# A change to a kernel

A Trainium2 kernel in Tile for eight cores. Each change is traced through the code before it is run; then its result is given, and at the end why.

## The inputs

From the reference program:

~~~python
kernel_name = 'mk_seq_postln_d1_jaxref_r8_bf8921'
_drawn_inputs = setup_float32
def setup_float32(seed: int=0):
    np.random.seed(seed)
    _w = jnp.asarray
    def _L0_attn_setup():
        import jax, jax.numpy as jnp
        import numpy as np
        DIM = 128
        HEADS = 16
        DIM_HEAD = 64
        key = jax.random.key(0)
        ks = jax.random.split(key, 6)
        inner = HEADS * DIM_HEAD
        s = lambda fan_in: 1.0 / np.sqrt(fan_in)
        return {'x': jax.random.normal(ks[0], (4, 512, DIM), dtype=jnp.float32), 'W_qkv': jax.random.normal(ks[1], (DIM, inner * 3), dtype=jnp.float32) * s(DIM), 'W_f': jax.random.normal(ks[2], (DIM_HEAD, DIM_HEAD), dtype=jnp.float32) * s(DIM_HEAD), 'b_f': jax.random.normal(ks[3], (DIM_HEAD,), dtype=jnp.float32) * 0.01, 'W_out': jax.random.normal(ks[4], (inner, DIM), dtype=jnp.float32) * s(inner), 'b_out': jax.random.normal(ks[5], (DIM,), dtype=jnp.float32) * 0.01}
    _L0_attn_in = _L0_attn_setup()
    def _L0_ffn_setup():
        import jax, jax.numpy as jnp
        import numpy as np
        NUM_EXPERTS = 8
        TOP_K = 2
        key = jax.random.key(0)
        ks = jax.random.split(key, 6)
        B, S, D, F = (2, 256, 128, 512)
        E = NUM_EXPERTS
        sd = 1.0 / np.sqrt(D)
        sf = 1.0 / np.sqrt(F)
        return {'x': jax.random.normal(ks[0], (B, S, D), dtype=jnp.float32), 'gate_w': jax.random.normal(ks[1], (E, D), dtype=jnp.float32) * sd, 'w1': jax.random.uniform(ks[2], (F, E, D), dtype=jnp.float32, minval=-sd, maxval=sd), 'b1': jax.random.uniform(ks[3], (E, F), dtype=jnp.float32, minval=-sd, maxval=sd), 'w2': jax.random.uniform(ks[4], (D, E, F), dtype=jnp.float32, minval=-sf, maxval=sf), 'b2': jax.random.uniform(ks[5], (E, D), dtype=jnp.float32, minval=-sf, maxval=sf)}
    _L0_ffn_in = _L0_ffn_setup()
    _d = {'L0_attn_x': _L0_attn_in['x'], 'L0_attn_W_qkv': _L0_attn_in['W_qkv'], 'L0_attn_W_f': _L0_attn_in['W_f'], 'L0_attn_b_f': _L0_attn_in['b_f'], 'L0_attn_W_out': _L0_attn_in['W_out'], 'L0_attn_b_out': _L0_attn_in['b_out'], 'L0_ffn_gate_w': _L0_ffn_in['gate_w'], 'L0_ffn_w1': _L0_ffn_in['w1'], 'L0_ffn_b1': _L0_ffn_in['b1'], 'L0_ffn_w2': _L0_ffn_in['w2'], 'L0_ffn_b2': _L0_ffn_in['b2']}
    _x0 = _d['L0_attn_x']
    _d['L0_attn_x'] = jax.random.normal(jax.random.fold_in(jax.random.key(0), 1), (8, 512, 128), dtype=_x0.dtype)
    del _x0
    return _d
def setup_float32(seed=0):
    import zlib
    import numpy as np
    out = dict(_drawn_inputs(seed))
    spreads = {}
    factors = {'L0_attn_b_f': 8.0, 'L0_attn_b_out': 4.464, 'L0_ffn_b1': 7.025, 'L0_ffn_b2': 4.959}
    for name, (base, spread) in spreads.items():
        noise = np.random.default_rng([zlib.crc32(name.encode()), seed]).standard_normal(out[name].shape)
        drawn = base * np.exp(spread * noise) if base else spread * noise
        out[name] = jnp.asarray(drawn.astype(out[name].dtype))
    for name, factor in factors.items():
        out[name] = (out[name] * factor).astype(out[name].dtype)
    return out
def setup_inputs():
    return {k: jnp.asarray(v).astype(jnp.bfloat16) for k, v in setup_float32(0).items()}
~~~

## The kernel

This version passes the check below.

~~~python
import concourse.bass as bass
from concourse import mybir
from concourse.masks import make_identity
from collections import deque
from contextlib import ExitStack
F32 = mybir.dt.float32
BF = mybir.dt.bfloat16
A = mybir.ActivationFunctionType
ALU = mybir.AluOpType
AX = mybir.AxisListType
def input_shard_spec():
    return {"L0_attn_x": (("core_a", "core_b", "hbm"), None, None)}
def kernel(tc, ins, outs):
    nc = tc.nc
    x = ins["L0_attn_x"]
    wqkv = ins["L0_attn_W_qkv"]
    wf = ins["L0_attn_W_f"]
    bfv = ins["L0_attn_b_f"]
    wo = ins["L0_attn_W_out"]
    bo = ins["L0_attn_b_out"]
    gw = ins["L0_ffn_gate_w"]
    w1 = ins["L0_ffn_w1"]
    b1 = ins["L0_ffn_b1"]
    w2 = ins["L0_ffn_w2"]
    b2 = ins["L0_ffn_b2"]
    out = outs[0]
    ET = mybir.EngineType
    with ExitStack() as st:
        cp = st.enter_context(tc.sbuf_pool(name="const", bufs=1))
        wk = st.enter_context(tc.sbuf_pool(name="work", bufs=3))
        sm = st.enter_context(tc.sbuf_pool(name="small", bufs=2))
        pp = st.enter_context(tc.psum_pool(name="pp", bufs=1))
        bankA = [pp.tile([128, 1024], F32, name=f"ba{i}") for i in range(2)]
        bankB = [pp.tile([128, 512], F32, name=f"bb{i}") for i in range(4)]
        ring = {"a": 0, "b": 0}
        def C(shape, dt, name):
            return cp.tile(shape, dt, name=name)
        def PA():
            ring["a"] += 1
            return bankA[(ring["a"] - 1) % 2]
        def PB():
            ring["b"] += 1
            return bankB[(ring["b"] - 1) % 4]
        def T16(p, n):
            return p[:].bitcast(BF)[:, 0:n * 128].rearrange("p (t c) -> p t c", t=n)
        xtm = C([128, 4, 128], BF, "xtm")
        xT = C([128, 4, 128], BF, "xT")
        xTn = C([128, 4, 128], BF, "xTn")
        wqkT = C([128, 16, 128], BF, "wqkT")
        wf2 = C([128, 64], BF, "wf2")
        w1n = C([128, 4, 8, 128], BF, "w1n")
        w1s = C([128, 8, 4, 128], BF, "w1s")
        wv = C([128, 1024], BF, "wv")
        wos = C([128, 8, 128], BF, "wos")
        w2T = C([128, 32, 128], BF, "w2T")
        w1T = C([128, 4096], BF, "w1T")
        brep = C([128, 128], BF, "brep")
        nb = C([128, 64], BF, "nb")
        bx = C([128, 2], F32, "bx")
        b512 = C([128, 1], F32, "b512")
        borep = C([128, 128], BF, "borep")
        b2p = C([128, 128], BF, "b2p")
        bgp = C([128, 128], BF, "bgp")
        bgs = C([128, 128], BF, "bgs")
        gwT = C([128, 8], BF, "gwT")
        cst = C([128, 128], BF, "cst")
        ones = C([128, 1], BF, "ones")
        ident = C([128, 128], BF, "ident")
        warm = C([128, 8], F32, "warm")
        wrm = C([128, 128], BF, "wrm")
        sel = C([128, 2], F32, "sel")
        mh = C([128, 4], F32, "mh")
        rec = C([128, 64], BF, "rec")
        kvT = C([128, 8, 128], BF, "kvT")
        x1m = C([128, 4, 129], BF, "x1m")
        gatep = C([128, 4, 128], BF, "gatep")
        wqf = C([128, 2048], BF, "wqf")
        kp = C([128, 4, 1024], BF, "kp")
        qp = C([128, 8, 512], BF, "qp")
        qs = C([128, 8, 512], BF, "qs")
        Kd = C([128, 8, 2], BF, "Kd")
        gt = C([128, 1024], BF, "gt")
        rn = C([128, 64], F32, "rn")
        M = C([128, 8, 128], BF, "M")
        x1T = C([128, 4, 128], BF, "x1T")
        acc = C([128, 4, 128], F32, "acc")
        accb = C([128, 4, 128], F32, "accb")
        gate = C([128, 4, 8], F32, "gate")
        of = C([128, 4, 128], BF, "of")
        every = [C([64, 8, 2, 128], BF, f"every{h}") for h in range(4)]
        ms = st.enter_context(ExitStack())
        ms.enter_context(tc.manual_schedule(engines={ET.PE, ET.Activation, ET.DVE, ET.Pool, ET.SP}))
        nc.sync.dma_start(out=wqkT[:, 8:16, :], in_=wqkv[:, 1024:2048], transpose=True)
        nc.scalar.dma_start(out=wf2[:], in_=wf[:, :].unsqueeze(0).broadcast_to([2, 64, 64]))
        nc.scalar.dma_start(out=xtm[:], in_=x[0].rearrange("(p t) c -> p t c", t=4))
        nc.vector.memset(warm[:], 0.0)
        nc.scalar.activation(warm[:], warm[:], A.Gelu_apprx_tanh)
        nc.vector.memset(wrm[:], 0.0)
        nc.vector.memset(cst[:], 1.0 / 128)
        nc.vector.memset(ones[:], 1.0)
        nc.vector.memset(bgp[:], 0.0)
        nc.vector.memset(bgs[:], 0.0)
        nc.vector.memset(b2p[:], 0.0)
        nc.gpsimd.dma_start(out=brep[:], in_=bfv[:].unsqueeze(0).unsqueeze(0).broadcast_to([128, 2, 64]))
        make_identity(nc, ident[:])
        nc.gpsimd.dma_start(out=bgp[0:32, :], in_=b1[:, :].rearrange("e (t f) -> (e t) f", f=128))
        nc.gpsimd.dma_start(out=bgp[32:40, :], in_=gw[:, :])
        nc.gpsimd.dma_start(out=borep[:], in_=bo[:].unsqueeze(0).broadcast_to([128, 128]))
        nc.gpsimd.dma_start(out=b2p[0:8, :], in_=b2[:, :])
        nc.sync.dma_start(out=wqkT[:, 0:8, :], in_=wqkv[:, 0:1024], transpose=True)
        w1r = w1[:, :, :].rearrange("(t p) e d -> p t e d", p=128)
        for h in range(2):
            nc.sync.dma_start(out=w1n[:, :, 4 * h:4 * h + 4, :], in_=w1r[:, :, 4 * h:4 * h + 4, :])
        nc.sync.dma_start(out=wv[:], in_=wqkv[:, 2048:3072])
        nc.sync.dma_start(out=wos[:], in_=wo[:, :].rearrange("(j p) c -> p j c", p=128))
        nc.vector.memset(sel[:], 0.0)
        nc.vector.memset(sel[0:64, 0:1], 1.0)
        nc.vector.memset(sel[64:128, 1:2], 1.0)
        nc.vector.memset(mh[:], -0.5)
        nc.vector.memset(kvT[:], 0.0)
        nc.vector.memset(x1m[:], 1.0)
        nc.vector.memset(gatep[:], 0.0)
        pw = bankB[3]
        for i in range(27):
            nc.tensor.matmul(pw[:, 0:128], wrm[:], wrm[:], start=True, stop=True)
        wqf4 = wqf[:].rearrange("p (g j r d) -> p g r j d", g=2, r=2, d=64)
        def fold(g, dst):
            for b in range(8):
                for r in range(2):
                    rs = slice(64 * r, 64 * r + 64)
                    nc.tensor.matmul(dst[r][:, b * 64:(b + 1) * 64], wqkT[rs, g * 8 + b, :], wf2[rs, :], start=True, stop=True)
        pfk = [bankB[0], bankB[1]]
        fold(1, pfk)
        pbc = bankB[3]
        nc.tensor.matmul(pbc[:, 0:1], brep[:], cst[:, 0:1], start=True, stop=True)
        nc.vector.tensor_scalar(nb[:], brep[:, 0:64], -1.0, None, ALU.mult)
        pxt = T16(bankB[2], 4)
        for t in range(4):
            nc.tensor.transpose(pxt[:, t], xtm[:, t], ident[:])
        pfk4 = [p[:].rearrange("p (j d) -> p j d", j=8) for p in pfk]
        nc.scalar.activation(wqf4[:, 1, 0, 0:4], pfk4[0][:, 0:4], A.Copy)
        nc.scalar.activation(wqf4[:, 1, 0, 4:8], pfk4[0][:, 4:8], A.Copy)
        nc.vector.tensor_copy(wqf4[:, 1, 1, 0:4], pfk4[1][:, 0:4])
        for t in range(4):
            nc.tensor.matmul(pbc[:, 1:2], xtm[:, t], ones[:], start=(t == 0), stop=(t == 3))
        nc.vector.tensor_copy(bx[:], pbc[:, 0:2])
        bcol, xcol = bx[:, 0:1], bx[:, 1:2]
        nc.vector.tensor_copy(xT[:], pxt)
        nc.vector.tensor_copy(wqf4[:, 1, 1, 4:8], pfk4[1][:, 4:8])
        for m in range(2):
            nc.gpsimd.tensor_copy(
                xTn[:, 2 * m:2 * m + 2].rearrange("p o (r q) -> p o r q", r=2),
                xT[:, 2 * m:2 * m + 2].rearrange("p r (q o) -> p o r q", o=2))
        xT2 = xTn[:].rearrange("p t n -> p (t n)")
        nc.gpsimd.tensor_copy(bgs[0:32, :], bgp[0:32, :])
        nc.gpsimd.tensor_tensor(bgs[32:40, 1:128], bgp[32:40, 0:127], bgp[32:40, 127:128].broadcast_to([8, 127]), ALU.subtract)
        for i in range(4):
            nc.tensor.matmul(bankA[1][:, 0:128], wrm[:], wrm[:], start=True, stop=True)
        pfq = bankA[0]
        fold(0, [pfq[:, 0:512], pfq[:, 512:1024]])
        pfq4 = pfq[:].rearrange("p (r j d) -> p r j d", r=2, d=64)
        for hj in range(2):
            nc.scalar.activation(wqf4[:, 0, :, 4 * hj:4 * hj + 4], pfq4[:, :, 4 * hj:4 * hj + 4], A.Copy)
        nb8 = nb[:].unsqueeze(1).broadcast_to([128, 8, 64])
        def ksum(g, t):
            for j in range(4 * g, 4 * g + 4):
                nc.tensor.matmul(pks[:, 4 * j + t:4 * j + t + 1], kp[:, t, j * 128:(j + 1) * 128], ones[:], start=True, stop=True)
        def GT(g, *ts):
            for t in ts:
                nc.tensor.matmul(pG[g][:, 0:512], xtm[:, t], kp[:, t, g * 512:(g + 1) * 512], start=(t == 0), stop=(t == 3))
        def gt_ev(g):
            nc.vector.scalar_tensor_tensor(
                gt[:, g * 512:(g + 1) * 512].rearrange("p (h d) -> p h d", h=8), brep[:, 0:64].unsqueeze(1).broadcast_to([128, 8, 64]), xcol,
                pG[g][:].rearrange("p (h d) -> p h d", h=8), ALU.mult, ALU.add)
        def kq_k(i, b):
            g, t = divmod(i, 4)
            pk = bankB[b]
            nc.tensor.matmul(pk[:], xT[:, t], wqf[:, 1024 + g * 512:1024 + (g + 1) * 512], start=True, stop=True)
            nc.vector.tensor_tensor(
                kp[:, t, g * 512:(g + 1) * 512].rearrange("p (h d) -> p h d", h=8),
                pk[:].rearrange("p (h d) -> p h d", h=8), nb8, ALU.max)
        def kq_q(i):
            pq = bankA[(i + 1) % 2]
            for j in (2 * i, 2 * i + 1):
                nc.tensor.matmul(pq[:, 512 * (j % 2):512 * (j % 2) + 512], wqf[:, j * 128:(j + 1) * 128], xT2, start=True, stop=True)
            nc.scalar.activation(qp[:, 2 * i:2 * i + 2].rearrange("p j n -> p (j n)"), pq[:], A.Relu, bias=bcol)
        def dummy(n):
            for i in range(n):
                nc.tensor.matmul(bankA[1][:, 0:128], wrm[:], wrm[:], start=True, stop=True)
        pG = [bankB[3], bankB[1]]
        kq_k(0, 0)
        kq_k(1, 2)
        kq_k(2, 1)
        kq_q(0)
        kq_k(3, 0)
        kq_q(1)
        pbg = T16(bankB[3], 1)[:, 0]
        nc.tensor.transpose(pbg, bgs[:], ident[:])
        nc.vector.tensor_copy(w1s[:, :, :, 0:1].rearrange("p e t o -> p (e t o)"), pbg[:, 0:32])
        nc.vector.tensor_copy(gwT[:], pbg[:, 32:40])
        kq_k(4, 2)
        kq_k(5, 1)
        kq_q(2)
        GT(0, 0, 1)
        kq_k(6, 0)
        GT(0, 2)
        kq_k(7, 2)
        GT(0, 3)
        gt_ev(0)
        kq_q(3)
        pks = bankB[0][:, 0:32]
        for t in range(4):
            ksum(0, t)
        GT(1, 0, 1)
        for t in range(4):
            ksum(1, t)
        GT(1, 2, 3)
        w2f = w2[:, :, :].rearrange("d e f -> d (e f)")
        for q in range(4):
            e0_, e1_ = 2 * q, 2 * q + 2
            nc.gpsimd.tensor_tensor(
                w1s[:, e0_:e1_, :, 1:128].rearrange("p e t d -> p t e d"),
                w1n[:, :, e0_:e1_, 0:127],
                w1n[:, :, e0_:e1_, 127:128].broadcast_to([128, 4, 2, 127]),
                ALU.subtract,
            )
            nc.sync.dma_start(
                out=w1T[:, q * 1024:(q + 1) * 1024].rearrange("p (b f) -> p b f", f=128),
                in_=w1s[:, e0_:e1_].rearrange("p e t d -> p (e t d)"),
                transpose=True,
            )
            if q < 2:
                nc.sync.dma_start(out=w2T[:, q * 16:(q + 1) * 16, :], in_=w2f[:, q * 2048:(q + 1) * 2048], transpose=True)
        nc.vector.tensor_scalar(b512[:], bcol, 512.0, None, ALU.mult)
        ks1 = C([128, 8], F32, "ks1")
        nc.vector.reduce_sum(ks1[:], pks.rearrange("p (j t) -> p j t", t=4), axis=AX.X)
        nc.vector.scalar_tensor_tensor(
            Kd[:], ks1[:].unsqueeze(2).broadcast_to([128, 8, 2]), b512[:, 0:1],
            sel[:].unsqueeze(1).broadcast_to([128, 8, 2]), ALU.add, ALU.mult)
        ring["b"] = 2
        pkv = {}
        def kv_mm(g):
            pkv[g] = PB()
            for j in range(4):
                jj = 4 * g + j
                nc.tensor.matmul(pkv[g][:, j * 128:(j + 1) * 128], wv[:, jj * 128:(jj + 1) * 128], gt[:, jj * 128:(jj + 1) * 128], start=True, stop=True)
        def kv_ev(g):
            p3 = pkv[g][:].rearrange("p (j d) -> p j d", j=4)
            sl = slice(4 * g, 4 * g + 4)
            nc.scalar.activation(kvT[0:64, sl, 0:64], p3[0:64, :, 0:64], A.Copy)
            if g == 0:
                nc.scalar.activation(kvT[64:128, sl, 64:128], p3[64:128, :, 64:128], A.Copy)
            else:
                nc.vector.tensor_copy(kvT[64:128, sl, 64:128], p3[64:128, :, 64:128])
        Mf = M[:].rearrange("p j c -> p (j c)")
        def M_mm(g):
            p = bankA[g]
            for j in range(4):
                jj = 4 * g + j
                nc.tensor.matmul(p[:, j * 128:(j + 1) * 128], kvT[:, jj], wos[:, jj], start=True, stop=True)
            nc.scalar.activation(Mf[:, g * 512:(g + 1) * 512], p[:, 0:512], A.Copy)
        def norm(ts):
            n0, n1 = 16 * ts[0], 16 * ts[-1] + 16
            pn = PB()
            for t in ts:
                for j in range(8):
                    c = 16 * t - n0 + 2 * j
                    nc.tensor.matmul(pn[:, c:c + 2], qp[:, j, t * 128:(t + 1) * 128], Kd[:, j], start=True, stop=True)
            def ev():
                nc.vector.tensor_scalar_add(rn[:, n0:n1], pn[:, 0:n1 - n0], 1e-6)
                with nc.allow_low_precision(reason="bf16 matmul operand"):
                    nc.vector.reciprocal(rec[:, n0:n1], rn[:, n0:n1])
            return ev
        pf = [None] * 4
        def bcast(t):
            p = T16(PB(), 8)
            for j in range(8):
                for r in range(2):
                    c = t * 16 + 2 * j + r
                    nc.tensor.transpose(p[64 * r:64 * r + 64, j], rec[:, c:c + 1].broadcast_to([128, 64]), ident[:])
            tok = slice(t * 128, (t + 1) * 128)
            return lambda: nc.vector.tensor_tensor(qs[:, :, tok], qp[:, :, t * 128:(t + 1) * 128], p, ALU.mult)
        def final(t):
            p = PA() if t < 2 else PB()
            o = p[:, 0:128]
            pf[t] = o
            nc.tensor.matmul(o, xT2[:, t * 128:(t + 1) * 128], ident[:], start=True, stop=False)
            nc.tensor.matmul(o, cst[:], borep[:], start=False, stop=False)
            for j in range(8):
                nc.tensor.matmul(o, qs[:, j, t * 128:(t + 1) * 128], M[:, j], start=False, stop=(j == 7))
        mvs = {}
        def bn(key, src):
            bst = sm.tile([128, 6], F32, name="bst")
            nc.vector.bn_stats(bst[:], src)
            mvs[key] = bst
        def agg(key):
            agg1(key)
            agg2(key)
        def agg1(key):
            bst = mvs.pop(key)
            mvs[key] = mv = sm.tile([128, 2], F32, name="mv")
            nc.vector.bn_aggr(mv[:], bst[:])
        def agg2(key):
            mv = mvs.pop(key)
            rstd = sm.tile([128, 1], F32, name="rstd")
            ve = sm.tile([128, 1], F32, name="ve")
            nc.vector.tensor_scalar_add(ve[:], mv[:, 1:2], 1e-5)
            nc.gpsimd.tensor_tensor(rstd[:], ve[:], mh[:, 0:1], ALU.pow)
            mvs[key] = (mv, rstd)
        def stats(key, src):
            bn(key, src)
            agg(key)
        def apply1(t):
            mv, rstd = mvs.pop(("a", t))
            nc.vector.tensor_scalar(x1m[:, t, 1:129], pf[t], mv[:, 0:1], rstd[:, 0:1], ALU.subtract, ALU.mult)
        pts = {}
        def trP(t):
            pts[t] = pt = T16(PB(), 1)[:, 0]
            nc.tensor.transpose(pt, x1m[:, t, 0:128], ident[:])
        def trC(t):
            nc.vector.tensor_copy(x1T[:, t], pts.pop(t))
        def tr(t):
            trP(t)
            trC(t)
        kv_mm(0)
        kv_ev(0)
        n0 = norm([0])
        gt_ev(1)
        n0()
        n1 = norm([1, 2, 3])
        kv_mm(1)
        kv_ev(1)
        n1()
        m0 = bcast(0)
        M_mm(0)
        M_mm(1)
        m0()
        bcast(1)()
        ring["a"] = 0
        final(0)
        bn(("a", 0), pf[0])
        m2 = bcast(2)
        final(1)
        agg(("a", 0))
        m2()
        m3 = bcast(3)
        apply1(0)
        bn(("a", 1), pf[1])
        trP(0)
        agg1(("a", 1))
        trC(0)
        agg2(("a", 1))
        final(2)
        m3()
        rt = {}
        def logits(hf):
            rt[hf] = pl = PB()
            for tt in range(2):
                nc.tensor.matmul(pl[:, tt * 8:(tt + 1) * 8], x1T[:, 2 * hf + tt], gwT[:], start=True, stop=True)
        def router(hf):
            ts = slice(2 * hf, 2 * hf + 2)
            S = [128, 2, 8]
            mx, z, mk, th, den, dr, ex = (sm.tile(S, F32, name=n) for n in ("mx", "z", "mk", "th", "den", "dr", "ex"))
            sme = sm.tile([128, 2], F32, name="sme")
            smr = sm.tile([128, 2], F32, name="smr")
            pl3 = rt[hf][:, 0:16].rearrange("p (t e) -> p t e", t=2)
            def s0():
                for tt in range(2):
                    nc.vector.max(mx[:, tt], pl3[:, tt])
            def s1():
                nc.vector.tensor_tensor(z[:], pl3, mx[:, :, 0:1].broadcast_to(S), ALU.subtract)
                nc.vector.tensor_tensor(mk[:], pl3, mx[:, :, 1:2].broadcast_to(S), ALU.is_ge)
                nc.scalar.activation(th[:], z[:], A.Tanh, scale=0.5)
            def s2():
                nc.vector.tensor_scalar(den[:], th[:], -1.0, 1.0, ALU.mult, ALU.add)
            def s3():
                nc.vector.reciprocal(dr[:], den[:])
            def s4():
                nc.vector.scalar_tensor_tensor(ex[:], th[:], 1.0, dr[:], ALU.add, ALU.mult)
            def s5():
                nc.vector.reduce_sum(sme[:], ex[:], axis=AX.X)
            def s6():
                nc.vector.reciprocal(smr[:], sme[:])
            def s7():
                for tt in range(2):
                    nc.vector.scalar_tensor_tensor(gate[:, 2 * hf + tt], ex[:, tt], smr[:, tt:tt + 1], mk[:, tt], ALU.mult, ALU.mult)
                nc.gpsimd.tensor_copy(gatep[:, ts, 0:8], gate[:, ts])
            return [s0, s1, s2, s3, s4, s5, s6, s7]
        gTs = C([128, 4, 128], BF, "gTs")
        b2s = {}
        pgts = {}
        def b2T(hf):
            pgts[hf] = pgt = T16(PB(), 2)
            for tt in range(2):
                nc.tensor.transpose(pgt[:, tt], gatep[:, 2 * hf + tt], ident[:])
        def b2C(hf):
            nc.vector.tensor_copy(gTs[:, 2 * hf:2 * hf + 2], pgts.pop(hf))
        def b2M(*ts):
            p = PB()
            for i, t in enumerate(ts):
                nc.tensor.matmul(p[:, 128 * i:128 * i + 128], gTs[:, t], b2p[:], start=True, stop=True)
            nc.scalar.activation(accb[:, ts[0]:ts[-1] + 1].rearrange("p t c -> p (t c)"), p[:, 0:128 * len(ts)], A.Copy)
        outv = out[:, :, :].rearrange("b (q o m r) c -> q b m o (r c)", o=2, m=2, r=2)
        hs_, hTs, ys = {}, {}, {}
        def H(s):
            t, ep = divmod(s, 4)
            p = PA()
            for r in range(2):
                for ft in range(4):
                    i = (2 * ep + r) * 4 + ft
                    nc.tensor.matmul(p[:, (r * 4 + ft) * 128:(r * 4 + ft + 1) * 128], w1T[:, i * 128:(i + 1) * 128], x1T[:, t], start=True, stop=True)
            hs_[s] = p
        def G(s):
            hT = wk.tile([128, 8, 128], BF, name="hT")
            nc.scalar.activation(hT[:].rearrange("p f n -> p (f n)"), hs_.pop(s)[:], A.Gelu_apprx_tanh)
            hTs[s] = hT
        def Y(s):
            t, ep = divmod(s, 4)
            hT = hTs.pop(s)
            y = PB()
            ys[s] = [y[:, 0:128], y[:, 128:256] if s < 15 else PB()[:, 0:128]]
            for r in range(2):
                for ft in range(4):
                    nc.tensor.matmul(ys[s][r], hT[:, r * 4 + ft, :], w2T[:, (2 * ep + r) * 4 + ft, :], start=(ft == 0), stop=(ft == 3))
        fill = deque()
        def filler():
            for _ in range(2 if len(fill) > 4 else 1):
                if fill:
                    fill.popleft()()
        first_b = {0: 6, 1: 1, 2: 5, 3: 1}
        def AC(s):
            t, ep = divmod(s, 4)
            y = ys.pop(s)
            for r in range(2):
                e = 2 * ep + r
                in1 = a_ = acc[:, t]
                if e == 0:
                    in1 = x1m[:, t, 1:129]
                elif e == first_b[t] or (e > first_b[t] and e % 2 and t > 0):
                    in1 = a_ = accb[:, t]
                nc.vector.scalar_tensor_tensor(a_, y[r], gate[:, t, e:e + 1], in1, ALU.mult, ALU.add)
                filler()
        def merge(eng, t):
            eng.tensor_tensor(acc[:, t], acc[:, t], accb[:, t], ALU.add)
        def ln2_steps(t):
            key = ("b", t)
            st_ = {}
            def ag():
                bst = mvs[key]
                st_["mv"] = mv = sm.tile([128, 2], F32, name="mv")
                nc.vector.bn_aggr(mv[:], bst[:])
            def pw_():
                mv = st_["mv"]
                rstd = sm.tile([128, 1], F32, name="rstd")
                ve = sm.tile([128, 1], F32, name="ve")
                (nc.vector if t == 3 else nc.gpsimd).tensor_scalar(ve[:], mv[:, 1:2], 1e-5, None, ALU.add)
                nc.gpsimd.tensor_tensor(rstd[:], ve[:], mh[:, 0:1], ALU.pow)
                mvs[key] = (mv, rstd)
            def ap():
                LN2(t)
                send(t)
            if t < 3:
                none = lambda: None
                return [lambda: merge(nc.gpsimd, t), none] + [none] * 2 * (t == 2) + [lambda: bn(key, acc[:, t]), ag, pw_, none, none, none, ap]
            return [lambda: merge(nc.vector, t), lambda: bn(key, acc[:, t]), ag, pw_, ap]
        def LN2(t):
            mv, rstd = mvs.pop(("b", t))
            eng = nc.gpsimd if t == 2 else nc.vector
            eng.tensor_scalar(of[:, t], acc[:, t], mv[:, 0:1], rstd[:, 0:1], ALU.subtract, ALU.mult)
        H(0)
        G(0)
        final(3)
        apply1(1)
        trP(1)
        bn(("a", 2), pf[2])
        trC(1)
        agg(("a", 2))
        H(1)
        G(1)
        bn(("a", 3), pf[3])
        agg(("a", 3))
        ring["b"] = 2
        logits(0)
        r0 = router(0)
        r0[0]()
        r0[1]()
        apply1(2)
        apply1(3)
        for f in r0[2:]:
            f()
        ring["b"] = 1
        H(2)
        G(2)
        Y(0)
        H(3)
        G(3)
        Y(1)
        AC(0)
        H(4)
        G(4)
        Y(2)
        AC(1)
        b2T(0)
        b2C(0)
        H(5)
        G(5)
        Y(3)
        b2M(0, 1)
        AC(2)
        trP(2)
        fill.append(lambda: trC(2))
        AC(3)
        cc = st.enter_context(tc.collective(replica_groups=[list(range(8))], shared_outs=[ev[:] for ev in every], sems=4))
        def send(t):
            inc = 0
            for r in range(2):
                inc += cc.remote_dma_broadcast_einops(every[t][:, :, r], of[64 * r:64 * r + 64, t], remote_sem=cc.sems[t], repeat="R p f -> S p R f")
            if t == 2:
                held.append(inc)
                return
            if t == 3:
                nc.scalar.activation(warm[:, 0:1], of[:, 3, 0:1], A.Copy)
                fetch(2, held[0], nc.scalar)
            fetch(t, inc, nc.sync)
        held = []
        def fetch(t, inc, eng):
            cc.wait_inc(cc.sems[t], inc, acquire=[every[t][:]])
            eng.dma_start(out=outv[:, :, t // 2, t % 2], in_=every[t][:].rearrange("q b r c -> q b (r c)"))
        for s in range(4, 16):
            if s + 2 < 16:
                H(s + 2)
                G(s + 2)
            if s == 9:
                b2T(1)
                b2C(1)
            Y(s)
            if s == 5:
                logits(1)
                fill.extend(router(1))
            if s == 10:
                b2M(2)
            if s == 11:
                b2M(3)
            if s == 4:
                trP(3)
                fill.append(lambda: trC(3))
            if s == 15:
                while fill:
                    fill.popleft()()
            AC(s)
            if s == 5:
                fill.extend(ln2_steps(0))
            if s in (7, 11):
                fill.extend(ln2_steps(s // 4))
        for f in ln2_steps(3):
            f()
~~~

## The check

Each version is built for the chip and then run in the instruction-level simulator with its race detector on. The run must end, and the outputs must be finite and agree with the reference within bounds. A version can fail by a data race, a semaphore race, a deadlock, NaN or inf, wrong values, a read of memory that it has not written, or a refusal by the build. The simulator fills memory that was never written with NaN and refuses most reads of bytes that still belong to an earlier tile. Tile gives a tile its slot at its first write; tiles of one tag take their slots in the order in which the code first writes them, while other ready work may be reordered; a deadlock over slots is found when the kernel is built. The race detector takes semaphore waits and drains, with what follows from them, as order. Queue order serves between TensorE's matmuls and transposes, except in the row-tile case below; on another engine it does not order a compute instruction's write after an earlier compute instruction's read, whatever the distance. It also counts as data races, when nothing orders them, two engines on one PSUM bank and 32-partition quadrant, reads included; two matmuls from different row tiles of one tiling mode into one bank and quadrant; and two Pool instructions in which different Q7 cores both read or both write the same 16 partitions, the cores being counted from each operand's start partition. A wait on an engine's compute instruction covers its earlier compute instructions. Most reads of SBUF or PSUM bytes last written under another tensor's name are refused, padding included.

## Change 1, to the kernel above

~~~diff
--- before.py
+++ after.py
@@ -84,7 +84,7 @@
         M = C([128, 8, 128], BF, "M")
         x1T = C([128, 4, 128], BF, "x1T")
         acc = C([128, 4, 128], F32, "acc")
-        accb = C([128, 4, 128], F32, "accb")
+        accb = C([128, 5, 128], F32, "accb")
         gate = C([128, 4, 8], F32, "gate")
         of = C([128, 4, 128], BF, "of")
         every = [C([64, 8, 2, 128], BF, f"every{h}") for h in range(4)]
@@ -248,10 +248,7 @@
             p3 = pkv[g][:].rearrange("p (j d) -> p j d", j=4)
             sl = slice(4 * g, 4 * g + 4)
             nc.scalar.activation(kvT[0:64, sl, 0:64], p3[0:64, :, 0:64], A.Copy)
-            if g == 0:
-                nc.scalar.activation(kvT[64:128, sl, 64:128], p3[64:128, :, 64:128], A.Copy)
-            else:
-                nc.vector.tensor_copy(kvT[64:128, sl, 64:128], p3[64:128, :, 64:128])
+            nc.scalar.activation(kvT[64:128, sl, 64:128], p3[64:128, :, 64:128], A.Copy)
         Mf = M[:].rearrange("p j c -> p (j c)")
         def M_mm(g):
             p = bankA[g]
@@ -350,7 +347,6 @@
         agg1(("a", 1))
         trC(0)
         agg2(("a", 1))
-        final(2)
         m3()
         rt = {}
         def logits(hf):
@@ -399,7 +395,7 @@
             p = PB()
             for i, t in enumerate(ts):
                 nc.tensor.matmul(p[:, 128 * i:128 * i + 128], gTs[:, t], b2p[:], start=True, stop=True)
-            nc.scalar.activation(accb[:, ts[0]:ts[-1] + 1].rearrange("p t c -> p (t c)"), p[:, 0:128 * len(ts)], A.Copy)
+            nc.scalar.activation(accb[:, ts[0] + 1:ts[-1] + 2].rearrange("p t c -> p (t c)"), p[:, 0:128 * len(ts)], A.Copy)
         outv = out[:, :, :].rearrange("b (q o m r) c -> q b m o (r c)", o=2, m=2, r=2)
         hs_, hTs, ys = {}, {}, {}
         def H(s):
@@ -427,21 +423,25 @@
             for _ in range(2 if len(fill) > 4 else 1):
                 if fill:
                     fill.popleft()()
-        first_b = {0: 6, 1: 1, 2: 5, 3: 1}
+        first_b = {0: 1, 1: 1, 2: 5, 3: 1}
+        def ab(t):
+            return accb[:, t + (t > 0)]
         def AC(s):
             t, ep = divmod(s, 4)
             y = ys.pop(s)
             for r in range(2):
                 e = 2 * ep + r
-                in1 = a_ = acc[:, t]
-                if e == 0:
-                    in1 = x1m[:, t, 1:129]
-                elif e == first_b[t] or (e > first_b[t] and e % 2 and t > 0):
-                    in1 = a_ = accb[:, t]
-                nc.vector.scalar_tensor_tensor(a_, y[r], gate[:, t, e:e + 1], in1, ALU.mult, ALU.add)
+                if e == 1 and t == 0:
+                    nc.vector.tensor_scalar(ab(0), y[r], gate[:, t, e:e + 1], None, ALU.mult)
+                else:
+                    a_ = ab(t) if e % 2 and e >= first_b[t] else acc[:, t]
+                    in1 = x1m[:, t, 1:129] if e == 0 else a_
+                    nc.vector.scalar_tensor_tensor(a_, y[r], gate[:, t, e:e + 1], in1, ALU.mult, ALU.add)
                 filler()
         def merge(eng, t):
-            eng.tensor_tensor(acc[:, t], acc[:, t], accb[:, t], ALU.add)
+            if t == 0:
+                eng.tensor_tensor(ab(0), ab(0), accb[:, 1], ALU.add)
+            eng.tensor_tensor(acc[:, t], acc[:, t], ab(t), ALU.add)
         def ln2_steps(t):
             key = ("b", t)
             st_ = {}
@@ -469,46 +469,49 @@
             eng.tensor_scalar(of[:, t], acc[:, t], mv[:, 0:1], rstd[:, 0:1], ALU.subtract, ALU.mult)
         H(0)
         G(0)
-        final(3)
+        final(2)
         apply1(1)
         trP(1)
+        final(3)
+        trC(1)
         bn(("a", 2), pf[2])
-        trC(1)
-        agg(("a", 2))
+        ring["b"] = 2
+        logits(0)
         H(1)
         G(1)
-        bn(("a", 3), pf[3])
-        agg(("a", 3))
-        ring["b"] = 2
-        logits(0)
         r0 = router(0)
         r0[0]()
         r0[1]()
-        apply1(2)
-        apply1(3)
-        for f in r0[2:]:
+        agg1(("a", 2))
+        bn(("a", 3), pf[3])
+        agg2(("a", 2))
+        r0[2]()
+        agg1(("a", 3))
+        r0[3]()
+        agg2(("a", 3))
+        for f in r0[4:]:
             f()
-        ring["b"] = 1
+        bankB[:] = [bankB[0], bankB[2], bankB[3], bankB[1]]
+        ring["b"] = 0
         H(2)
         G(2)
         Y(0)
+        apply1(2)
         H(3)
         G(3)
         Y(1)
+        fill.append(lambda: apply1(3))
         AC(0)
         H(4)
         G(4)
         Y(2)
         AC(1)
-        b2T(0)
-        b2C(0)
         H(5)
         G(5)
+        b2T(0)
         Y(3)
-        b2M(0, 1)
         AC(2)
-        trP(2)
-        fill.append(lambda: trC(2))
+        b2C(0)
         AC(3)
         cc = st.enter_context(tc.collective(replica_groups=[list(range(8))], shared_outs=[ev[:] for ev in every], sems=4))
         def send(t):
@@ -530,25 +533,27 @@
             if s + 2 < 16:
                 H(s + 2)
                 G(s + 2)
+            if s == 4:
+                b2M(0, 1)
             if s == 9:
                 b2T(1)
                 b2C(1)
             Y(s)
-            if s == 5:
+            if s in (4, 5):
+                trP(s - 2)
+                fill.appendleft(lambda t=s - 2: trC(t))
+            if s == 6:
                 logits(1)
-                fill.extend(router(1))
+                fill.extendleft(reversed(router(1)))
             if s == 10:
                 b2M(2)
             if s == 11:
                 b2M(3)
-            if s == 4:
-                trP(3)
-                fill.append(lambda: trC(3))
             if s == 15:
                 while fill:
                     fill.popleft()()
             AC(s)
-            if s == 5:
+            if s == 4:
                 fill.extend(ln2_steps(0))
             if s in (7, 11):
                 fill.extend(ln2_steps(s // 4))
~~~

### Trace

1. Hunks in order.
 - `accb` grows from 4 to 5 slices (512 bytes more per partition).
 - `kv_ev`: the second copy is now on ScalarE for both groups.
 - `final(2)` leaves the place before `m3()`.
 - `b2M` writes `accb` slices shifted by one.
 - `first_b[0]` becomes 1, `ab(t)` is new, `AC` is rewritten with a `tensor_scalar` for t=0, e=1, and `merge(0)` gains an add.
 - Prologue: `final(2)`, `final(3)`, `logits(0)`, `bn`/`agg`, `apply1(2)` and `apply1(3)` move; `bankB` is permuted and `ring["b"]=0`; `b2T(0)`, `b2C(0)` move and `b2M(0,1)`, `trP(2)` leave.
 - Loop: `b2M(0, 1)` at s=4, `trP(2)`/`trP(3)` at s=4/5, `logits(1)` at s=6, `ln2_steps(0)` after `AC(4)`.

2. `kv_ev`. Both copies read `p3` on ScalarE, at partitions 0:64 and 64:128, into disjoint parts of `kvT`. ScalarE may read PSUM, and the g=0 form already starts at partition 64. `M_mm` follows in code order and waits through the tile dependencies. Closed.

3. PSUM ring up to the permutation. Does any `PB()` hand out a bank whose content is still to be read later in the code? From `ring["b"] = 2`: kv0 B2, norm0 B3, norm123 B0, kv1 B1, bcast(0) B2, bcast(1) B3, bcast(2) B0, bcast(3) B1, trP(0) B2. Then `final(2)` takes B3 (bcast(1) was consumed at once), `trP(1)` B0 (read by `m2()` before), `final(3)` B1 (read by `m3()` before). `ring["b"] = 2` puts `logits(0)` in B2, whose `trC(0)` is past. `logits(0)` needs `x1T` slices 0 and 1, and `trC(1)` is coded just before it. `pf[2]` is in B3 and `pf[3]` in B1, still live.

4. A ring: `final(0)` A0, `final(1)` A1. `H(0)` takes A0 after `apply1(0)`. `H(1)` takes A1, and `apply1(1)` is coded earlier, as is `bn(("a", 1), pf[1])`. Each later H(s) takes A(s%2), whose previous occupant was read by the `G` placed right behind its `H`. Closed.

5. Permutation: the list is now [B0, B2, B3, B1]; `PB` indexes the same list object, changed in place, so the new order is seen. `pf` holds access patterns to B3 and B1, so it does not move. Trips:
 - `Y(0)` B0; `trC(1)` is past.
 - `apply1(2)` reads B3.
 - `Y(1)` B2; router steps 0 and 1, the only readers of `pl3`, are past.
 - `AC(0)` reads B0, and its first filler runs `apply1(3)` on B1.
 - `Y(2)` B3, after `apply1(2)`.
 - `AC(1)` reads B2.
 - `b2T(0)` B1, after `apply1(3)`.
 - `Y(3)` B0, after `AC(0)`.
 - `AC(2)` reads B3, `b2C(0)` B1, `AC(3)` B0.
 No live bank is overwritten.

6. Loop, ring 5 on entry. s=4: `b2M(0,1)` B2 (AC(1) past), `Y(4)` B3, `trP(2)` B1 (`b2C(0)` past). s=5: `Y(5)` B0, `trP(3)` B2 (the ScalarE copy of `b2M` is past). s=6: `Y(6)` B3, `logits(1)` B1 (needs `trC(2)` past; step 7). s=7: `Y(7)` B0. s=8: `Y(8)` B2. s=9: `b2T(1)` B3 after AC(6), `Y(9)` B1, which needs router(1) steps 0 and 1 past. s=10: B0 and B2. s=11: B3 and B1. s=12 to 14: B0, B2, B3. s=15: B1 and B0. All earlier readers stand before, given step 7.

7. The `fill` queue. `AC(0)` pops `apply1(3)`. s=4: `trC(2)` is popped in AC(4), then 9 steps of ln2(0) are added. s=5: `trC(3)` goes in front, 10 entries; AC(5) pops trC(3), merge, none, bn, leaving 6. So `logits(1)` at s=6 finds both `x1T` slices written. `H(8)` at s=6 reads `x1T[:, 2]` after AC(4); `H(12)` at s=10 is later still. `extendleft(reversed(...))` keeps s0 to s7 in order: AC(6) pops s0 to s3, AC(7) pops s4 to s7. `AC(8)` reads `gate[:, 2]` and comes after; `b2T(1)` at s=9 reads `gatep` after s7. Is anything left at the end? 15 entries after s=7, 11, 7, 3, 1, then 12 after adding ln2(2); 8, 4, 2, and s=15 flushes the rest. `send(2)` thus precedes `send(3)`, so `held[0]` exists.

8. Slots of `small`, bufs=2, under a manual order: does a third tile wait for a release coded later on the same queue? `mv` number 3 (agg1 of a,2) needs `apply1(0)`; number 4 needs `apply1(1)`, now coded before both. Number 5 (ln2(0), in AC(8)) needs `apply1(2)`; number 6 (AC(10)) needs `apply1(3)` from AC(0). Number 7 (AC(13)) needs LN2(0), popped in AC(9); number 8 needs LN2(1), in AC(12). `rstd` follows the same pattern. `bst` 3 and 4 reuse slots freed by the `agg1` of a,0 and a,1. Router tags are used twice each. Closed without a cycle. `hT`, bufs=3: G(3) needs Y(0), G(4) Y(1), G(5) Y(2), G(6) Y(3), each coded before it.

9. `accb` indices. `ab` gives slices 0, 2, 3, 4. `b2M(0,1)` writes `accb[:, 1:3]`; `b2M(2)` writes 3:4; `b2M(3)` writes 4:5. Is slice 0 read before it is written? At e=1, t=0 `nc.vector.tensor_scalar(ab(0), y[r], gate[:, t, e:e + 1], None, ALU.mult)` overwrites it; e=3, 5, 7 add to it. For t=1, odd e adds onto slice 2, which holds the bias from `b2M(0, 1)`, coded before AC(4). For t=2, e=5 falls at s=10 and `b2M(2)` is before `AC(10)`; e=1 and 3 go to `acc`. For t=3, `b2M(3)` is at s=11. Each e lands in exactly one sum.

10. `merge(0)` runs in AC(5): slice 0 plus slice 1 (the bias of t=0), then into `acc`. Both operands are SBUF, so the Pool engine is legal. The second Pool add reads what the first wrote, on the same partitions and hence the same cores, and Tile adds the wait. The bias is counted once for every t.

11. New operands: `tensor_scalar` on VectorE has one PSUM input and a [128,1] fp32 SBUF scalar, writing fp32 SBUF; the two-scalar form with `None` occurs at `nb`. `x1m[:, t, 1:129]` for t=2, 3 is written by `apply1` before `trP` and AC(8). `mvs` keys: each `agg2` stores the pair before its `apply1` pops it.

12. Do matmul groups interleave in one bank and lose bits? By the Trainium skill's PSUM page, a `first_mm` clears the bits of the whole bank in its quadrants. Between the start and stop of each `Y` or `final` group no other group writes that bank: r=0 stops before r=1 starts. Bank sharing between engines is within single tiles, which Tile serializes.

13. Weighing: no fault was found. The riskiest access is `Y(2)` and `b2T(0)` reusing B3 and B1 while `pf[2]` and `pf[3]` lived there. It is closed by `apply1(2)` coded before `Y(2)` and by `fill.append(lambda: apply1(3))` popped in `AC(0)`. The forecast is that the version passes.

Verdict before the run: it passes the check (chance of passing: 91 in 100).

### Result

The version passed the check.

## Why change 1 passed

A near version read memory that it had not written, or went out of bounds:

~~~text
concourse.bass_interp.WorkerFailure: Worker process crashed during simulation: 1 (exit code 1), 2 (exit code 1), 3 (exit code 1), 4 (exit code 1), 5 (exit code 1), 6 (exit code 1), 7 (exit code 1), 8 (exit code 1)
Worker 1 raised RuntimeError: Attempt to read data for sbuf tensor x1T_151 (id: 45) accessed memory that's uninitialized
(The other workers' errors are in this exception's `raised`, and on stderr.)
~~~

From that version to this one:

~~~diff
--- before.py
+++ after.py
@@ -542,5 +542,5 @@
             if s in (4, 5):
                 trP(s - 2)
-                fill.append(lambda t=s - 2: trC(t))
+                fill.appendleft(lambda t=s - 2: trC(t))
             if s == 6:
                 logits(1)
~~~

The place most easily broken is `x1T[:, 3]`. Its transpose `trP(3)` is coded at s=5, but its copy goes through the `fill` queue, and `logits(1)`, coded at s=6, reads it with `x1T[:, 2 * hf + tt]`.

`fill.appendleft(lambda t=s - 2: trC(t))` keeps this right. After AC(4) the queue holds the nine entries of `ln2_steps(0)`. With the copy in front there are ten, and AC(5) pops two per filler call, four in all: `trC(3)`, the merge, a no-op and `bn`. The copy therefore stands before `logits(1)`.

The near version's only differing line is `fill.append(...)`. `trC(2)` is still popped in AC(4), because the queue was empty. `trC(3)` lands tenth; AC(5) pops the first four and six remain, `trC(3)` last. `logits(1)` then reads `x1T` slice 3 with no earlier write. The message names the tensor, "sbuf tensor x1T_151", and "accessed memory that's uninitialized". It names no slice; slice 3 is likely, from the queue count.

The deciding rule is the check's: most reads of memory not yet written fail, as the read of `x1T` by `logits(1)` did here. Tile cannot order a read after a write that the code issues later.

The trace in hindsight. The forecast was right. Step 7 decided it: ten entries at s=5, `trC(3)` first out, six left, `x1T` complete before `logits(1)`. The near run supports that count from the other side.

The recount gives the same bank sequence, the same queue lengths (15, 11, 7, 3, 1, then 12, 8, 4, 2) and the same `mv` reuse in AC(8), AC(10) and AC(13).

Step 13 ranked the reuse of B3 and B1 as riskiest, while the near run failed on the `x1T` copy that step 7 had closed. The pass settles the slot order of step 8 at the build and the `accb` slices of step 9 for the simulator only; a chip was not run.

To carry over. When a copy is deferred through a work queue that also holds other steps, count its position and the pops per trip up to the first reader in code order, and check which end of the queue it enters.
